# Earlier loads at the two phase boundaries: first attention key, value and query loads, first FFN-phase tile loads, and the buffers behind them

A Trainium2 kernel in raw Bass, reviewed for correctness before it was run.

## The reference

~~~python
import numpy as np
import jax
import jax.numpy as jnp
def _softmax(x, axis=-1):
    return jax.nn.softmax(x, axis=axis)
def _gelu(x):
    return jax.nn.gelu(x, approximate=True)
def _silu(x):
    return jax.nn.silu(x)
def _sigmoid(x):
    return jax.nn.sigmoid(x)
def _layernorm(x, axis=-1, eps=1e-05):
    m = jnp.mean(x, axis=axis, keepdims=True)
    v = jnp.var(x, axis=axis, keepdims=True)
    return (x - m) / jnp.sqrt(v + eps)
def _scatter_add(tgt, idx, src, axis=0):
    return tgt.at[idx].add(src)
def _segment_sum(src, seg, n):
    return jax.ops.segment_sum(src, seg, n)
kernel_name = 'mk_seq_postln_d1_jaxref_r4_e78b05'
def setup_inputs(seed: int=0):
    np.random.seed(seed)
    _w = jnp.asarray
    def _L0_attn_setup():
        import jax, jax.numpy as jnp
        import numpy as np
        DIM = 256
        HEADS = 16
        HEAD_DIM = DIM // HEADS
        COLLAPSE_THRESHOLD = 0.27
        SHARPNESS = 15.0
        LN_EPS = 1e-05
        NORM_EPS = 1e-12
        def _layernorm(x, gamma, beta):
            mu = jnp.mean(x, axis=-1, keepdims=True)
            var = jnp.mean(jnp.square(x - mu), axis=-1, keepdims=True)
            return (x - mu) * jax.lax.rsqrt(var + LN_EPS) * gamma + beta
        def _l2_normalize(x):
            n = jnp.sqrt(jnp.sum(jnp.square(x), axis=-1, keepdims=True))
            return x / jnp.maximum(n, NORM_EPS)
        key = jax.random.key(seed)
        ks = jax.random.split(key, 9)
        B, T = (2, 512)
        s = 1.0 / np.sqrt(DIM)
        sh = 1.0 / np.sqrt(HEAD_DIM)
        return {'x': jax.random.normal(ks[0], (B, T, DIM), dtype=jnp.float32), 'w_q': jax.random.normal(ks[1], (DIM, DIM), dtype=jnp.float32) * s, 'w_k': jax.random.normal(ks[2], (DIM, DIM), dtype=jnp.float32) * s, 'w_v': jax.random.normal(ks[3], (DIM, DIM), dtype=jnp.float32) * s, 'g_q': jax.random.normal(ks[4], (HEAD_DIM,), dtype=jnp.float32) * sh, 'g_k': jax.random.normal(ks[5], (HEAD_DIM,), dtype=jnp.float32) * sh, 'w_o': jax.random.normal(ks[6], (DIM, DIM), dtype=jnp.float32) * s, 'b_o': jnp.zeros((DIM,), dtype=jnp.float32), 'gamma': jnp.ones((DIM,), dtype=jnp.float32), 'beta': jnp.zeros((DIM,), dtype=jnp.float32)}
    _L0_attn_in = _L0_attn_setup()
    def _L0_ffn_setup():
        import jax, jax.numpy as jnp
        import numpy as np
        BLOCK = 16
        _GRID = jnp.array([0.0, 0.5, 1.0, 1.5, 2.0, 3.0, 4.0, 6.0], dtype=jnp.float32)
        _MID = jnp.array([0.25, 0.75, 1.25, 1.75, 2.5, 3.5, 5.0], dtype=jnp.float32)
        def fp4_quant_dequant(x):
            shape = x.shape
            xb = x.reshape(shape[:-1] + (shape[-1] // BLOCK, BLOCK))
            scale = jnp.max(jnp.abs(xb), axis=-1, keepdims=True) / 6.0
            scale = jnp.maximum(scale, jnp.float32(1e-12))
            xn = xb / scale
            idx = jnp.searchsorted(_MID, jnp.abs(xn))
            q = _GRID[idx] * jnp.sign(xn) * scale
            return q.reshape(shape)
        def fp4_linear(x, w):
            xq = fp4_quant_dequant(x)
            wq = fp4_quant_dequant(w)
            return jnp.einsum('bsk,nk->bsn', xq, wq)
        key = jax.random.key(seed)
        k1, k2, k3, k4 = jax.random.split(key, 4)
        H, I = (256, 704)
        x = jax.random.normal(k1, (4, 1024, H), dtype=jnp.float32)
        w_gate = jax.random.normal(k2, (I, H), dtype=jnp.float32) * 0.02
        w_up = jax.random.normal(k3, (I, H), dtype=jnp.float32) * 0.02
        w_down = jax.random.normal(k4, (H, I), dtype=jnp.float32) * 0.02
        return {'x': x, 'w_gate': w_gate, 'w_up': w_up, 'w_down': w_down}
    _L0_ffn_in = _L0_ffn_setup()
    _d = {'L0_attn_x': _L0_attn_in['x'], 'L0_attn_w_q': _L0_attn_in['w_q'], 'L0_attn_w_k': _L0_attn_in['w_k'], 'L0_attn_w_v': _L0_attn_in['w_v'], 'L0_attn_g_q': _L0_attn_in['g_q'], 'L0_attn_g_k': _L0_attn_in['g_k'], 'L0_attn_w_o': _L0_attn_in['w_o'], 'L0_attn_b_o': _L0_attn_in['b_o'], 'L0_attn_gamma': _L0_attn_in['gamma'], 'L0_attn_beta': _L0_attn_in['beta'], 'L0_ffn_w_gate': _L0_ffn_in['w_gate'], 'L0_ffn_w_up': _L0_ffn_in['w_up'], 'L0_ffn_w_down': _L0_ffn_in['w_down']}
    _x0 = _d['L0_attn_x']
    _d['L0_attn_x'] = jax.random.normal(jax.random.fold_in(jax.random.key(seed), 1), (2, 4096, 256), dtype=_x0.dtype)
    del _x0
    return _d
def reference(L0_attn_x, L0_attn_w_q, L0_attn_w_k, L0_attn_w_v, L0_attn_g_q, L0_attn_g_k, L0_attn_w_o, L0_attn_b_o, L0_attn_gamma, L0_attn_beta, L0_ffn_w_gate, L0_ffn_w_up, L0_ffn_w_down):
    def _L0_attn_ref(x, w_q, w_k, w_v, g_q, g_k, w_o, b_o, gamma, beta):
        import jax, jax.numpy as jnp
        import numpy as np
        DIM = 256
        HEADS = 16
        HEAD_DIM = DIM // HEADS
        COLLAPSE_THRESHOLD = 0.27
        SHARPNESS = 15.0
        LN_EPS = 1e-05
        NORM_EPS = 1e-12
        def _layernorm(x, gamma, beta):
            mu = jnp.mean(x, axis=-1, keepdims=True)
            var = jnp.mean(jnp.square(x - mu), axis=-1, keepdims=True)
            return (x - mu) * jax.lax.rsqrt(var + LN_EPS) * gamma + beta
        def _l2_normalize(x):
            n = jnp.sqrt(jnp.sum(jnp.square(x), axis=-1, keepdims=True))
            return x / jnp.maximum(n, NORM_EPS)
        B, T, D = x.shape
        x_norm = _layernorm(x, gamma, beta)
        q = (x_norm @ w_q).reshape(B, T, HEADS, HEAD_DIM).transpose(0, 2, 1, 3)
        k = (x_norm @ w_k).reshape(B, T, HEADS, HEAD_DIM).transpose(0, 2, 1, 3)
        v = (x @ w_v).reshape(B, T, HEADS, HEAD_DIM).transpose(0, 2, 1, 3)
        q = _l2_normalize(q)
        k = _l2_normalize(k)
        align = jnp.einsum('bhqd,bhkd->bhqk', q, k)
        resonance = 0.5 + 0.5 * jnp.tanh((align - COLLAPSE_THRESHOLD) * SHARPNESS)
        gate_q = 0.25 + 0.75 * jax.nn.sigmoid(jnp.einsum('bhtd,d->bht', q, g_q))
        gate_k = 0.25 + 0.75 * jax.nn.sigmoid(jnp.einsum('bhtd,d->bht', k, g_k))
        modulation = resonance * gate_q[..., :, None] * gate_k[..., None, :]
        fused = jnp.einsum('bhqk,bhkd->bhqd', modulation, v)
        fused = fused.transpose(0, 2, 1, 3).reshape(B, T, HEADS * HEAD_DIM)
        return fused @ w_o + b_o
    def _L0_ffn_ref(x, w_gate, w_up, w_down):
        import jax, jax.numpy as jnp
        import numpy as np
        BLOCK = 16
        _GRID = jnp.array([0.0, 0.5, 1.0, 1.5, 2.0, 3.0, 4.0, 6.0], dtype=jnp.float32)
        _MID = jnp.array([0.25, 0.75, 1.25, 1.75, 2.5, 3.5, 5.0], dtype=jnp.float32)
        def fp4_quant_dequant(x):
            shape = x.shape
            xb = x.reshape(shape[:-1] + (shape[-1] // BLOCK, BLOCK))
            scale = jnp.max(jnp.abs(xb), axis=-1, keepdims=True) / 6.0
            scale = jnp.maximum(scale, jnp.float32(1e-12))
            xn = xb / scale
            idx = jnp.searchsorted(_MID, jnp.abs(xn))
            q = _GRID[idx] * jnp.sign(xn) * scale
            return q.reshape(shape)
        def fp4_linear(x, w):
            xq = fp4_quant_dequant(x)
            wq = fp4_quant_dequant(w)
            return jnp.einsum('bsk,nk->bsn', xq, wq)
        gate = fp4_linear(x, w_gate)
        y = fp4_linear(x, w_up)
        h = jax.nn.silu(gate) * y
        return fp4_linear(h, w_down)
    x = L0_attn_x
    x = _layernorm(x + _L0_attn_ref(x, L0_attn_w_q, L0_attn_w_k, L0_attn_w_v, L0_attn_g_q, L0_attn_g_k, L0_attn_w_o, L0_attn_b_o, L0_attn_gamma, L0_attn_beta), axis=-1)
    x = _layernorm(x + _L0_ffn_ref(x, L0_ffn_w_gate, L0_ffn_w_up, L0_ffn_w_down), axis=-1)
    return x
_drawn_inputs = setup_inputs
def setup_inputs(seed=0):
    import zlib
    import numpy as np
    out = dict(_drawn_inputs(seed))
    spreads = {'L0_attn_b_o': (0.0, 0.8), 'L0_attn_gamma': (1.0, 0.2), 'L0_attn_beta': (0.0, 0.1)}
    factors = {}
    for name, (base, spread) in spreads.items():
        noise = np.random.default_rng([zlib.crc32(name.encode()), seed]).standard_normal(out[name].shape)
        drawn = base * np.exp(spread * noise) if base else spread * noise
        out[name] = jnp.asarray(drawn.astype(out[name].dtype))
    for name, factor in factors.items():
        out[name] = (out[name] * factor).astype(out[name].dtype)
    return out
~~~

## The kernel before

This version passed the check below.

Parts that the change does not touch are left out, as marked.

~~~python
from contextlib import ExitStack
import numpy as np
import concourse.bass as bass
from concourse import mybir
F32 = mybir.dt.float32
BF16 = mybir.dt.bfloat16
I32 = mybir.dt.int32
ALU = mybir.AluOpType
ACT = mybir.ActivationFunctionType
AX_X = mybir.AxisListType.X
P = 128
B, T, D = 2, 4096, 256
H, HD = 16, 16
F = 704
DC = D // P
BLK = 512
TB = BLK // P
NBLK = B * T // BLK
QB = T // BLK
KT = T // P
HG = 4
NG = H // HG
NS = TB * 2 * H
NUNIT = B * NG * QB
NT = B * T // P
FT_FULL = F // P
FR = F - FT_FULL * P
FH = F // 2
NW = 2 * FT_FULL + 1
SHARP, THRESH = 15.0, 0.27
LN_EPS, NORM_EPS, QUANT_EPS = 1e-5, 1e-12, 1e-12
RSQRT_SEED = float(0x5F3759DF)
EXPONENT = 0x7F800000
ROUNDER = 1.5 * 2.0 ** 22
TIE_DOWN = 1.0 - 2.0 ** -22
PAIRS = [(0, 0), (0, 1), (0, 2), (1, 0), (1, 1), (2, 0)]
KROWS = HD * len(PAIRS)
CHUNK = 8
NCH = KT // CHUNK
GROUPS = [4, 3, 3, 3, 4, 3, 3, 3, 3, 3] * 4
BANK = (0, 4)
SUM_BANK = 7
NGRP = len(GROUPS)
FIRST = [sum(GROUPS[:g]) for g in range(NGRP)]
SBUFS = 4
assert sum(GROUPS) == KT * HG and NGRP % SBUFS == 0 and min(GROUPS) == 3
def quads_with(g):
    end = FIRST[g] + GROUPS[g]
    return range(FIRST[g] // HG, end // HG)
PT_BANKS = (7, 0, 1, 2, 7, 3)
GT_BANK = 3
WEIGHT_LOADS = 9
FFN_LOADS = 5
A_CHAIN = 14
C_CHAIN = 22
RING = 8
# ... lines 57 to 71 left out
def build(nc, x, w_q, w_k, w_v, g_q, g_k, w_o, b_o, gamma, beta, w_gate, w_up, w_down, out):
    qd = nc.dram_tensor("q_parts", [B, 3, D, T], BF16).ap()
    kd = nc.dram_tensor("k_parts", [B, 3, D, T], BF16).ap()
    gqd = nc.dram_tensor("q_gates", [B, H, T], F32).ap()
    vd = nc.dram_tensor("v_gated", [B, NG, P, KT, HG * HD], F32).ap()
    fd = nc.dram_tensor("fused_t", [B, D, T], F32).ap()
# ... lines 78 to 80 left out
    with ExitStack() as ctx:
        def sb(name, shape, dt=F32):
            return ctx.enter_context(nc.sbuf_tensor(name, shape, dt))
        def sem(name):
            return ctx.enter_context(nc.semaphore(name))
        ps = ctx.enter_context(nc.psum_tensor("ps", [P, 8, 512], F32))
        idf = sb("idf", [P, P])
        idb = sb("idb", [P, P], BF16)
        wqk = sb("wqk", [P, DC, 2 * D])
        wv = sb("wv", [P, DC, D])
        wo = sb("wo", [P, DC, D])
        wdot = sb("wdot", [P, DC, 2 * H])
        wtmp = sb("wtmp", [P, 2 * D])
        gqk = sb("gqk", [P, 2, HD])
        gam = sb("gam", [P, DC])
        bet = sb("bet", [P, DC])
        bo = sb("bo", [P, D])
        wgu = sb("wgu", [P, NW, D])
        wdn = sb("wdn", [P, DC, F])
        wguT = sb("wguT", [P, DC, 2 * F])
        wdnT = sb("wdnT", [P, FT_FULL + 1, D])
        s_w = sem("s_w")
        s_ffn = sem("s_ffn")
        s_id0 = sem("s_id0")
        s_id = sem("s_id")
        s_wdot = sem("s_wdot")
        dve_step = sem("dve_step")
        dve_pass = sem("dve_pass")
        room = sb("room", [P, 8192])
        room2 = sb("room2", [P, SBUFS * 4 * BLK])
        def carve(base, at, shape, dt=F32):
            words = int(np.prod(shape)) // (4 // mybir.dt.size(dt))
            ap = base[:, at:at + words]
            if dt != F32:
                ap = ap.bitcast(dt)
            names = "abc"[:len(shape)]
            if len(shape) > 1:
                ap = ap.rearrange(f"p ({' '.join(names)}) -> p {' '.join(names)}", **dict(zip(names, shape)))
            return ap
        qk = carve(room, 0, [2, TB, 2 * D])
        sq = carve(room, 4096, [TB, 2 * D])
        xin = carve(room, 6144, [2, TB * D])
        part = [carve(room2, 1024 * m, [TB, 2 * D], BF16) for m in range(3)]
        pt = carve(room2, 3072, [12, BLK], BF16)
        xh = sb("xh", [P, TB, D])
        st = sb("st", [P, TB, 6])
        mv = sb("mv", [P, TB, 2])
        xnT = sb("xnT", [P, DC, BLK])
        xT = sb("xT", [P, DC, BLK])
        vz = sb("vz", [P, 2, TB, D + 2 * H])
        gT = sb("gT", [H, BLK])
        gate = sb("gate", [P, TB, 2 * H])
        sm = sb("sm", [P, 6, NS + TB])
        a_x = [sem("a_x0"), sem("a_x1")]
        a_xh = sem("a_xh")
        a_tr = sem("a_tr")
        a_xnT = sem("a_xnT")
        a_xT = sem("a_xT")
        a_qkv = sem("a_qkv")
        a_ev = sem("a_ev")
        a_ss = sem("a_ss")
        a_z = sem("a_z")
        a_sig = sem("a_sig")
        a_gate = sem("a_gate")
        a_qn = sem("a_qn")
        a_hi = sem("a_hi")
        a_r1 = sem("a_r1")
        a_mid = sem("a_mid")
        a_lo = sem("a_lo")
        a_vg = sem("a_vg")
        a_pt = sem("a_pt")
        a_gt = sem("a_gt")
        a_evA = sem("a_evA")
        a_evD = sem("a_evD")
        a_gT = sem("a_gT")
        a_out = [sem(f"a_out{r}") for r in range(6)]
        a_outg = sem("a_outg")
        a_outv = sem("a_outv")
        ks = room[0:KROWS, :].bitcast(BF16).rearrange("p (h t) -> p h t", h=HG)
        res = carve(room2, 0, [SBUFS, 4, BLK])
        vt = sb("vt", [P, KT * HG * HD + HD])
        qn = sb("qn", [KROWS, HG, BLK], BF16)
        qs = sb("qs", [KROWS, HG, BLK], BF16)
        gqb = sb("gqb", [P, BLK])
        fs = sb("fs", [P, BLK])
        b_k = [sem(f"b_k{c}") for c in range(NCH)]
        b_v = [sem(f"b_v{c}") for c in range(NCH)]
        b_qn = sem("b_qn")
        b_q = sem("b_q")
        b_sc = sem("b_sc")
        b_act = sem("b_act")
        b_pv = sem("b_pv")
        b_ev = sem("b_ev")
        b_gq = sem("b_gq")
        b_st = sem("b_st")
        w_q_done = sem("w_q_done")
        xr = carve(room, 0, [4, D])
        x1 = carve(room, 1024, [RING, D])
        ft = carve(room, 3072, [2, DC, P])
        xq = carve(room, 3584, [D])
        xqT = carve(room, 3840, [2, DC, P])
        xo = carve(room, 4352, [2, D])
        sg = carve(room, 4864, [F])
        hb = carve(room2, 0, [2, F])
        hq = carve(room2, 2 * F, [F])
        hqT = carve(room2, 3 * F, [FT_FULL + 1, P])
        x_xn = carve(room2, 3 * F + 768, [D])
        x_e = carve(room2, 3 * F + 1024, [D])
        x_t = carve(room2, 3 * F + 1280, [D])
        x_s = sb("x_s", [P, 2, 2, D // 16])
        q_xn = sb("q_xn", [P, F])
        q_e = sb("q_e", [P, F])
        q_t = sb("q_t", [P, F])
        q_s = sb("q_s", [P, 2, 2, F // 16])
        cs = sb("cs", [P, 16])
        lnc = sb("lnc", [P, 5, 2])
        lst = sb("lst", [P, 2, 6])
        lmv = sb("lmv", [P, 2, 2])
        c_xl = [sem(f"c_xl{i}") for i in range(4)]
        c_f = [sem(f"c_f{i}") for i in range(2)]
        c_xb = sem("c_xb")
        c_P = sem("c_P")
        c_r = sem("c_r")
        c_ln = sem("c_ln")
        c_x1 = sem("c_x1")
        c_xinv = sem("c_xinv")
        c_xxn = sem("c_xxn")
        c_xe = sem("c_xe")
        c_xa = sem("c_xa")
        c_xt = sem("c_xt")
        c_xq = sem("c_xq")
        c_X = sem("c_X")
        c_xT = sem("c_xT")
        c_Gg = sem("c_Gg")
        c_Gu = sem("c_Gu")
        c_sg = sem("c_sg")
        c_su = sem("c_su")
        c_hinv = sem("c_hinv")
        c_hxn = sem("c_hxn")
        c_he = sem("c_he")
        c_ha = sem("c_ha")
        c_ht = sem("c_ht")
        c_hq = sem("c_hq")
        c_H = sem("c_H")
        c_hT = sem("c_hT")
        c_D = sem("c_D")
        c_fin = sem("c_fin")
        c_out = sem("c_out")
        c_st = [sem(f"c_st{i}") for i in range(2)]
        c_wt = sem("c_wt")
        c_wev = sem("c_wev")
        def wait(eng, s, v):
            if not isinstance(v, int) or v > 0:
                eng.wait_ge(s, v)
        def bank16(b):
            return ps[:, b, :].bitcast(BF16)
        block = ctx.enter_context(nc.Block())
        def a_steps(fori, step):
            for k in range(4):
                step(k, k % 2)
            with fori(2, NBLK // 2 - 1) as r:
                for par in range(2):
                    step(2 * r + par, par)
            for k in range(NBLK - 2, NBLK + 2):
                step(k, k % 2)
        def c_steps(fori, step, before=lambda first, r: None):
            lo, hi = RING, NT - 4
            for s in range(-3, lo):
                step(s, s % 4)
            with fori(lo // 4, hi // 4) as r:
                before(True, r - lo // 4)
                for q in range(4):
                    step(4 * r + q, q)
            before(False, (hi - lo) // 4)
            for s in range(hi, NT + 3):
                step(s, s % 4)
        def has(k, lo, hi):
            return not isinstance(k, int) or lo <= k < hi
        @block.sync
        def _(sp):
            def rows(w):
                return w.rearrange("(c p) n -> p c n", p=P)
            nf = FT_FULL * P
            sp.dma_start(xin[:, 0].rearrange("p (t d) -> p t d", t=TB), x_blk[0]).then_inc(a_x[0], 16)
            sp.dma_start(gam[:, :], gamma.rearrange("(c p) -> p c", p=P),
                         allow_slow_non_contiguous=True).then_inc(s_w, 16)
            sp.dma_start(bet[:, :], beta.rearrange("(c p) -> p c", p=P),
                         allow_slow_non_contiguous=True).then_inc(s_w, 16)
            sp.dma_start(wqk[:, :, 0:D], rows(w_q)).then_inc(s_w, 16)
            sp.dma_start(wqk[:, :, D:2 * D], rows(w_k)).then_inc(s_w, 16)
            sp.dma_start(wv[:, :, :], rows(w_v)).then_inc(s_w, 16)
            for m, g in enumerate((g_q, g_k)):
                sp.dma_start(gqk[:, m, :], g.rearrange("(a d) -> a d", a=1).to_broadcast([P, HD])).then_inc(s_w, 16)
            sp.dma_start(wo[:, :, :], rows(w_o)).then_inc(s_w, 16)
            sp.dma_start(bo[:, :], b_o.rearrange("(a d) -> a d", a=1).to_broadcast([P, D])).then_inc(s_w, 16)
            sp.dma_start(xin[:, 1].rearrange("p (t d) -> p t d", t=TB), x_blk[1]).then_inc(a_x[1], 16)
            for i, w in enumerate((w_gate, w_up)):
                sp.dma_start(wgu[:, i * FT_FULL:(i + 1) * FT_FULL, :], rows(w[0:nf, :])).then_inc(s_ffn, 16)
                sp.dma_start(wgu[i * FR:(i + 1) * FR, NW - 1, :], w[nf:F, :]).then_inc(s_ffn, 16)
            sp.dma_start(wdn[:, :, :], rows(w_down)).then_inc(s_ffn, 16)
            def a_step(k, par):
                m, n = k - 2, k - 1
                if has(k + 2, 0, NBLK):
                    wait(sp, a_tr, 2 * (k + 1))
                    sp.dma_start(xin[:, par].rearrange("p (t d) -> p t d", t=TB), x_blk[k + 2]).then_inc(a_x[par], 16)
                def parts(r):
                    if r in (2, 5):
                        wait(sp, a_evD, 2 * m + r // 3 + 1)
                    else:
                        wait(sp, a_evA, 4 * m + r - r // 3 + 1)
                    dst = (qd, kd)[r % 2][m // QB, r // 2, :, bass.ds((m % QB) * BLK, BLK)]
                    sp.dma_start(dst.rearrange("(c r) t -> r c t", r=P), pt[:, 2 * r:2 * r + 2, :])\
                      .then_inc(a_out[r], 16)
                if has(m, 0, NBLK):
                    parts(0)
                    wait(sp, a_gT, m + 1)
                    sp.dma_start(gqd[m // QB, :, bass.ds((m % QB) * BLK, BLK)], gT[:, :]).then_inc(a_outg, 16)
                    parts(1)
                    parts(2)
                if has(n, 0, NBLK):
                    wait(sp, a_vg, n + 1)
                    for g in range(NG):
                        sp.dma_start(vd[n // QB, g, :, bass.ds((n % QB) * TB, TB), :],
                                     vz[:, 1 - par, :, g * HG * HD:(g + 1) * HG * HD]).then_inc(a_outv, 16)
                if has(m, 0, NBLK):
                    parts(3)
                    parts(4)
                    parts(5)
            a_steps(sp.Fori, a_step)
            for r in range(6):
                sp.wait_ge(a_out[r], 16 * NBLK)
            sp.wait_ge(a_outg, 16 * NBLK)
            sp.wait_ge(a_outv, 16 * NG * NBLK)
            def load_chunk(j, c):
                tk, vw = CHUNK * P, CHUNK * HG * HD
                b, g = j // NG, j % NG
                for m, (pk, _) in enumerate(PAIRS):
                    sp.dma_start(ks[m * HD:(m + 1) * HD, :, c * tk:(c + 1) * tk],
                                 kd[b, pk, bass.ds(g * HG * HD, HG * HD), c * tk:(c + 1) * tk]
                                 .rearrange("(h d) t -> d h t", d=HD)).then_inc(b_k[c], 16)
                sp.dma_start(vt[:, c * vw:(c + 1) * vw],
                             vd[b, g, :, c * CHUNK:(c + 1) * CHUNK, :].rearrange("p k e -> p (k e)"))\
                  .then_inc(b_v[c], 16)
            for c in range(NCH):
                load_chunk(0, c)
            with sp.Fori(1, B * NG) as j:
                for c in range(NCH):
                    sp.wait_ge(b_pv, (j * QB - 1) * KT + (c + 1) * CHUNK)
                    load_chunk(j, c)
            def load_tile(k, q4):
                b, i = k // KT, k % KT
                wait(sp, c_r, k - 3)
                sp.dma_start(xr[:, q4], x_tile[k]).then_inc(c_xl[q4], 16)
                wait(sp, c_P, k - 1)
                sp.dma_start(ft[:, q4 % 2], fd[b, :, bass.ds(i * P, P)].rearrange("(c r) t -> r c t", r=P))\
                  .then_inc(c_f[q4 % 2], 16)
            def store_tile(k, q4):
                wait(sp, c_out, k + 1)
                sp.dma_start(out_tile[k], xo[:, q4 % 2]).then_inc(c_st[q4 % 2], 16)
            sp.wait_ge(b_st, 16 * HG * NUNIT)
            for k in range(8):
                load_tile(k, k % 4)
            with sp.Fori(0, NT // 4 - 2) as r:
                for q in range(4):
                    store_tile(4 * r + q, q)
                    load_tile(4 * r + 8 + q, q)
            for k in range(NT - 8, NT):
                store_tile(k, k % 4)
            for q in range(2):
                sp.wait_ge(c_st[q], 16 * (NT // 2))
        @block.gpsimd
        def _(pool):
            pool.memset(idf[:, :], 0.0).then_inc(s_id0, 1)
            pool.wait_ge(s_id0, 1)
            pool.affine_select(out=idf[:, :], in_=idf[:, :], compare_op=ALU.not_equal, fill=1.0, base=0,
                               pattern=[[-1, P]], channel_multiplier=1).then_inc(s_id0, 1)
            pool.wait_ge(s_id0, 2)
            pool.tensor_copy(idb[:, :], idf[:, :]).then_inc(s_id, 1)
            pool.memset(vt[:, KT * HG * HD:], 0.0).then_inc(b_ev, 1)
            def a_step(k, par):
                n, par = k - 1, 1 - par
                if not has(n, 0, NBLK):
                    return
                v = vz[:, par, :, 0:D].rearrange("p t (h d) -> p t h d", d=HD)
                wait(pool, a_gate, n + 1)
                pool.tensor_tensor(v, v, bcast(gate[:, :, H:2 * H], HD), ALU.mult).then_inc(a_vg, 1)
                wait(pool, a_mid, n + 1)
                wait(pool, a_pt, 6 * n)
                pool.tensor_tensor(part[2], qk[:, par], part[1], ALU.subtract).then_inc(a_lo, 1)
            a_steps(pool.Fori, a_step)
            def load_q(u):
                b, g, i = u // (NG * QB), (u // QB) % NG, u % QB
                for m, (_, pq) in enumerate(PAIRS):
                    pool.dma_start(qn[m * HD:(m + 1) * HD, :, :],
                                   qd[b, pq, bass.ds(g * HG * HD, HG * HD), bass.ds(i * BLK, BLK)]
                                   .rearrange("(h d) t -> d h t", d=HD)).then_inc(b_qn, 16)
            for r in range(6):
                pool.wait_ge(a_out[r], 16 * NBLK)
            pool.wait_ge(a_outg, 16 * NBLK)
            load_q(0)
            with pool.Fori(0, NUNIT) as u:
                b, g, i = u // (NG * QB), (u // QB) % NG, u % QB
                pool.wait_ge(b_q, u + 1)
                load_q((u + 1) % NUNIT)
                pool.wait_ge(b_ev, u + 1)
                for h in range(HG):
                    pool.dma_start(gqb[32 * h:32 * h + 32, :],
                                   gqd[b, bass.ds(g * HG + h, 1), bass.ds(i * BLK, BLK)]
                                   .to_broadcast([32, BLK])).then_inc(b_gq, 16)
                pool.wait_ge(b_ev, u + 2)
                for h in range(HG):
                    pool.dma_start(fd[b, bass.ds((g * HG + h) * HD, HD), bass.ds(i * BLK, BLK)],
                                   fs[32 * h:32 * h + HD, :]).then_inc(b_st, 16)
                pool.wait_ge(b_st, 16 * HG * (u + 1))
            def blocks(a):
                return a.rearrange("p (n e) -> p n e", e=16)
            def c_step(s, q4):
                kx, kh = s + 1, s - 1
                if has(kx, 0, NT):
                    wait(pool, c_xinv, kx + 1)
                    wait(pool, c_xt, kx)
                    pool.tensor_tensor(blocks(x_xn), blocks(x1[:, kx % RING]),
                                       bcast(x_s[:, (q4 + 1) % 2, 1], 16), ALU.mult).then_inc(c_xxn, 1)
                if has(kh, 0, NT):
                    wait(pool, c_hinv, kh + 1)
                    wait(pool, c_ht, kh)
                    pool.tensor_tensor(blocks(q_xn[:, :]), blocks(hb[:, (q4 + 1) % 2]),
                                       bcast(q_s[:, (q4 + 1) % 2, 1], 16), ALU.mult).then_inc(c_hxn, 1)
                if has(kx, 0, NT):
                    wait(pool, c_xt, kx + 1)
                    wait(pool, c_X, kx)
                    pool.tensor_tensor(blocks(xq), blocks(x_t), bcast(x_s[:, (q4 + 1) % 2, 0], 16),
                                       ALU.mult).then_inc(c_xq, 1)
                k, q = s + 3, (q4 + 3) % 4
                if has(k, 0, NT):
                    wait(pool, c_xl[q], 16 * (k // 4 + 1))
                    pool.tensor_tensor(xr[:, q], xr[:, q], bo[:, :], ALU.add).then_inc(c_xb, 1)
                if has(kh, 0, NT):
                    wait(pool, c_ht, kh + 1)
                    wait(pool, c_H, kh)
                    pool.tensor_tensor(blocks(hq), blocks(q_t[:, :]), bcast(q_s[:, (q4 + 1) % 2, 0], 16),
                                       ALU.mult).then_inc(c_hq, 1)
            c_steps(pool.Fori, c_step)
        @block.scalar
        def _(act):
            def a_step(k, par):
                n, m = k - 1, k - 2
                def parts(r):
                    if has(m, 0, NBLK):
                        wait(act, a_pt, 6 * m + r + 1)
                        wait(act, a_out[r], 16 * m)
                        act.copy(pt[:, 2 * r:2 * r + 2, :], bank16(PT_BANKS[r])).then_inc(a_evA, 1)
                def tile(t):
                    if has(k, 0, NBLK):
                        wait(act, a_qkv, TB * k + t + 1)
                        if t == 0:
                            wait(act, a_lo, k - 1)
                            wait(act, a_outv, 16 * NG * (k - 1))
                            wait(act, a_ss, k)
                        b = 4 + t % 2
                        act.copy(qk[:, par, t], ps[:, b, :])
                        act.activation(sq[:, t], ps[:, b, :], ACT.Square)
                        act.copy(vz[:, par, t], ps[:, 6, 0:D + 2 * H]).then_inc(a_ev, 1)
                if has(k, 0, NBLK):
                    wait(act, a_tr, 2 * (k + 1))
                    wait(act, a_qkv, TB * k)
                    act.copy(xT[:, :, :], ps[:, 2:4, :]).then_inc(a_xT, 1)
                parts(0)
                tile(0)
                if has(m, 0, NBLK):
                    wait(act, a_gt, m + 1)
                    wait(act, a_outg, 16 * m)
                    act.copy(gT[:, :], ps[0:H, GT_BANK, :]).then_inc(a_gT, 1)
                parts(1)
                tile(1)
                if has(n, 0, NBLK):
                    wait(act, a_z, n + 1)
                    act.activation(sm[:, 5, 0:NS], sm[:, 4, 0:NS], ACT.Sigmoid).then_inc(a_sig, 1)
                if has(n, 0, NBLK):
                    wait(act, a_qn, n + 1)
                    wait(act, a_pt, 6 * n - 4)
                    act.copy(part[0], qk[:, 1 - par]).then_inc(a_hi, 1)
                tile(2)
                parts(3)
                parts(4)
                tile(3)
                if has(n, 0, NBLK):
                    wait(act, a_r1, n + 1)
                    wait(act, a_pt, 6 * n - 2)
                    wait(act, a_lo, n)
                    act.copy(part[1], qk[:, 1 - par]).then_inc(a_mid, 1)
            a_steps(act.Fori, a_step)
            with act.Fori(0, NUNIT) as u:
                for g in range(NGRP):
                    n, b = GROUPS[g], BANK[g % 2]
                    act.wait_ge(b_sc, u * NGRP + g + 1)
                    act.activation(res[:, g % SBUFS, 0:n, :], ps[:, b:b + n, :], ACT.Sigmoid,
                                   scale=2 * SHARP, bias=-2 * SHARP * THRESH).then_inc(b_act, 1)
            act.wait_ge(c_wt, 1)
            flat = ps[:, :, :].rearrange("p b n -> p (b n)")
            wd = wdnT[:, :, :].rearrange("p j n -> p (j n)")
            act.copy(wd[:, 0:FT_FULL * D], flat[:, 0:FT_FULL * D])
            act.copy(wd[0:FR, FT_FULL * D:], flat[0:FR, FT_FULL * D:(FT_FULL + 1) * D]).then_inc(c_wev, 1)
            for c in range(DC):
                act.wait_ge(c_wt, 2 + c)
                o, nf = (3 * 512, 0)[c], FT_FULL * P
                act.copy(wguT[:, c, 0:nf], flat[:, o:o + nf])
                act.copy(wguT[:, c, F:F + nf], flat[:, o + nf:o + 2 * nf])
                act.copy(wguT[:, c, nf:F], flat[:, o + 2 * nf:o + 2 * nf + FR])
                act.copy(wguT[:, c, F + nf:], flat[:, o + 2 * nf + FR:o + 2 * F]).then_inc(c_wev, 1)
            def rounders(e, ready, k, done):
                wait(act, ready, k + 1)
                act.activation(e, e, ACT.Relu, scale=ROUNDER, bias=-ROUNDER).then_inc(done, 1)
            def c_step(s, q4):
                if has(s + 1, 0, NT):
                    rounders(x_e, c_xe, s + 1, c_xa)
                if has(s, 0, NT):
                    wait(act, c_Gg, s + 1)
                    wait(act, c_su, s)
                    act.activation(sg.rearrange("p (a n) -> p a n", a=2), ps[:, 2:4, 0:FH],
                                   ACT.Silu).then_inc(c_sg, 1)
                k = s - 2
                if has(k, 0, NT):
                    wait(act, c_H, k + 1)
                    wait(act, c_D, k)
                    act.copy(hqT[:, 0:FT_FULL, :].rearrange("p j n -> p (j n)"),
                             flat[:, 6 * 512:6 * 512 + FT_FULL * P])
                    act.copy(hqT[0:FR, FT_FULL, :],
                             flat[0:FR, 6 * 512 + FT_FULL * P:6 * 512 + (FT_FULL + 1) * P]).then_inc(c_hT, 1)
                k = s + 1
                if has(k, 0, NT):
                    wait(act, c_X, k + 1)
                    wait(act, c_Gu, k - 1)
                    act.copy(xqT[:, (q4 + 1) % 2].rearrange("p c n -> p (c n)"), ps[:, 0, D:2 * D]).then_inc(c_xT, 1)
                if has(s - 1, 0, NT):
                    rounders(q_e[:, :], c_he, s - 1, c_ha)
                wait(act, c_ln, s + 3)
                k = s + 2
                if has(k, 0, NT):
                    xk = x1[:, k % RING]
                    act.activation(xk, xk, ACT.Identity, scale=lnc[:, 1, 0:1], bias=lnc[:, 4, 0:1]).then_inc(c_x1, 1)
                k = s - 3
                if has(k, 0, NT):
                    o = xo[:, (q4 + 1) % 2]
                    act.activation(o, o, ACT.Identity, scale=lnc[:, 1, 1:2], bias=lnc[:, 4, 1:2]).then_inc(c_out, 1)
            c_steps(act.Fori, c_step)
        @block.vector
        def _(dve):
            chain = Chain(dve, dve_step)
            mark, need, after = chain.mark, chain.need, chain.after
            def rsqrt(y, v, ha, t):
                dve.tensor_scalar(ha, v, -0.5, None, ALU.mult)
                after(dve.tensor_scalar(y.bitcast(I32), v.bitcast(I32), -0.5, RSQRT_SEED, ALU.mult, ALU.add))
                for _ in range(3):
                    after(dve.tensor_tensor(t, y, y, ALU.mult))
                    after(dve.tensor_tensor(t, t, ha, ALU.mult))
                    after(dve.scalar_tensor_tensor(out=y, in0=t, scalar=1.5, in1=y, op0=ALU.add, op1=ALU.mult))
            def quantize(dst, src, w):
                nb = w // 16
                s3, xn3, t3 = (a.rearrange("p (n e) -> p n e", e=16) for a in (src, q_xn[:, 0:w], q_t[:, 0:w]))
                scale, inv = q_s[:, 0, 0, 0:nb], q_s[:, 0, 1, 0:nb]
                xn, e, t = q_xn[:, 0:w], q_e[:, 0:w], q_t[:, 0:w]
                after(dve.tensor_reduce(scale, s3, AX_X, ALU.max, apply_absolute_value=True))
                after(dve.tensor_scalar(scale, scale, 1 / 6, QUANT_EPS, ALU.mult, ALU.max))
                after(dve.reciprocal(inv, scale))
                after(dve.tensor_scalar(inv, inv, TIE_DOWN, None, ALU.mult))
                after(dve.tensor_tensor(xn3, s3, bcast(inv, 16), ALU.mult))
                after(dve.tensor_scalar(e.bitcast(I32), xn.bitcast(I32), EXPONENT, None, ALU.bitwise_and))
                after(dve.tensor_scalar(e, e, ROUNDER, ROUNDER, ALU.mult, ALU.max))
                after(dve.tensor_tensor(t, xn, e, ALU.add))
                after(dve.tensor_tensor(t, t, e, ALU.subtract))
                return dve.tensor_tensor(dst.rearrange("p (n e) -> p n e", e=16), t3, bcast(scale, 16), ALU.mult)
            dve.wait_ge(s_w, 16 * WEIGHT_LOADS)
            for c in range(DC):
                after(dve.tensor_tensor(wtmp.rearrange("p (m h d) -> p m h d", m=2, d=HD),
                                        wqk[:, c, :].rearrange("p (m h d) -> p m h d", m=2, d=HD),
                                        gqk[:, :, :].unsqueeze(2).to_broadcast([P, 2, H, HD]), ALU.mult))
                dve.tensor_reduce(wdot[:, c, :], wtmp.rearrange("p (n d) -> p n d", d=HD),
                                  AX_X, ALU.add).then_inc(s_wdot, 1)
                dve.wait_ge(s_wdot, c + 1)
            def inverse_roots(k, par, n):
                K, N = has(k, 0, NBLK), has(n, 0, NBLK)
                c0, c1 = (0 if N else NS), (NS + TB if K else NS)
                if K:
# ... lines 565 to 592 left out
            def a_step(k, par):
                n, m, other = k - 1, k - 2, 1 - par
                if has(k, 0, NBLK):
                    wait(dve, a_tr, 2 * k + 1)
                    wait(dve, a_qkv, TB * k)
                    for c in range(DC):
                        ins = dve.tensor_scalar(xnT[:, c, :], ps[:, c, :], gam[:, c:c + 1], bet[:, c:c + 1],
                                                ALU.mult, ALU.add)
                    ins.then_inc(a_xnT, 1)
# ... lines 602 to 611 left out
                def parts(r):
                    if has(m, 0, NBLK):
                        wait(dve, a_pt, 6 * m + r + 1)
                        wait(dve, a_out[r], 16 * m)
                        dve.tensor_copy(pt[:, 2 * r:2 * r + 2, :], bank16(PT_BANKS[r])).then_inc(a_evD, 1)
                parts(2)
# ... lines 618 to 643 left out
            for n in range(DC + NW):
                rows, w = (wdn[:, n, :], F) if n < DC else (wgu[:, n - DC, :], D)
                quantize(rows, rows, w).then_inc(w_q_done, 1)
                dve.wait_ge(w_q_done, n + 1)
            with dve.Fori(0, NUNIT) as u:
                dve.wait_ge(b_qn, 16 * len(PAIRS) * (u + 2))
                dve.wait_ge(b_sc, (u + 1) * NGRP)
                dve.tensor_copy(qs[:, :, :], qn[:, :, :]).then_inc(b_q, 1)
                dve.wait_ge(b_gq, 16 * HG * (u + 1))
                dve.wait_ge(b_pv, (u + 1) * KT)
                dve.tensor_tensor(fs[:, :], ps[:, SUM_BANK, :], gqb[:, :], ALU.mult).then_inc(b_ev, 1)
            def c_step(s, q4):
                kx, kl, kh, kf = s + 1, s + 2, s - 1, s - 3
                X, L, HH, FI, S = (has(k, 0, NT) for k in (kx, kl, kh, kf, s))
# ... lines 658 to 699 left out
                LN = L or FI
# ... lines 701 to 767 left out
                if has(kr, 0, NT):
                    wait(dve, c_P, kr + 1)
                    wait(dve, c_xb, kr + 1)
                    wait(dve, c_xT, kr - 1)
                    dve.tensor_tensor(x1[:, kr % RING], ps[:, 0, 0:D], xr[:, (q4 + 3) % 4], ALU.add)\
                       .then_inc(c_r, 1)
                if HH:
# ... lines 775 to 792 left out
        def _(pe):
            def a_step(k, par):
                m = k - 2
                K, M = has(k, 0, NBLK), has(m, 0, NBLK)
                def parts(r):
                    if not M:
                        return
                    if r % 2 == 0:
                        wait(pe, (a_hi, a_mid, a_lo)[r // 2], m + 1)
                    if r == 3 and K:
                        wait(pe, a_xT, k + 1)
# ... lines 804 to 822 left out
                def tile(t):
                    if K:
                        tok = slice(t * P, (t + 1) * P)
                        wait(pe, a_ev, TB * k + t - 1)
                        for c in range(DC):
                            pe.matmul(ps[:, 4 + t % 2, :], xnT[:, c, tok], wqk[:, c, :], start=c == 0, stop=c == DC - 1)
                        wait(pe, a_ev, TB * k + t)
                        for c in range(DC):
                            pe.matmul(ps[:, 6, D:D + 2 * H], xnT[:, c, tok], wdot[:, c, :],
                                      start=c == 0, stop=c == DC - 1)
                        if t == 0:
                            wait(pe, a_xT, k + 1)
                        for c in range(DC):
                            ins = pe.matmul(ps[:, 6, 0:D], xT[:, c, tok], wv[:, c, :], start=c == 0, stop=c == DC - 1)
                        ins.then_inc(a_qkv, 1)
                if M:
# ... lines 839 to 875 left out
            def scores(g, keys_in):
                for i in range(GROUPS[g]):
                    kt, h = divmod(FIRST[g] + i, HG)
                    if h == 0 and kt % CHUNK == 0:
                        pe.wait_ge(b_k[kt // CHUNK], 16 * len(PAIRS) * keys_in)
# ... lines 881 to 883 left out
            def sums(kt, keys_in):
                if kt % CHUNK == 0:
                    pe.wait_ge(b_v[kt // CHUNK], 16 * keys_in)
                if kt % CHUNK == CHUNK - 1 and kt < KT - 1:
                    pe.wait_ge(b_v[kt // CHUNK + 1], 16 * keys_in)
                for h in range(HG):
                    n = kt * HG + h
                    g = max(i for i in range(NGRP) if FIRST[i] <= n)
                    ins = pe.matmul(ps[32 * h:32 * h + 32, SUM_BANK, :], vt[:, n * HD:n * HD + 32],
# ... lines 893 to 900 left out
            scores(1, 1)
            with pe.Fori(0, NUNIT) as u:
                here = u // QB + 1
                nxt = (u + 1) % NUNIT // QB + 1
                for g in range(NGRP):
                    pe.wait_ge(b_act, u * NGRP + g + 1)
# ... lines 907 to 932 left out
            def c_step(s, q4):
# ... lines 934 to 953 left out
                if has(kp, 0, NT):
                    wait(pe, c_f[1 - q2], 16 * (kp // 2 + 1))
                    wait(pe, c_r, kp)
                    for c in range(DC):
                        ins = pe.matmul(ps[:, 0, 0:D], ft[:, 1 - q2, c, :], wo[:, c, :], start=c == 0, stop=c == DC - 1)
                    ins.then_inc(c_P, 1)
                kx = s + 1
# ... lines 961 to 975 left out
_INS = ["L0_attn_x", "L0_attn_w_q", "L0_attn_w_k", "L0_attn_w_v", "L0_attn_g_q", "L0_attn_g_k", "L0_attn_w_o",
        "L0_attn_b_o", "L0_attn_gamma", "L0_attn_beta", "L0_ffn_w_gate", "L0_ffn_w_up", "L0_ffn_w_down"]
def kernel(**inputs):
# ... lines 979 to 982 left out
    for name in _INS:
        a = np.ascontiguousarray(inputs[name])
        arrays[f"in_{name}_dram"] = a
        args.append(nc.dram_tensor(f"in_{name}_dram", a.shape, mybir.dt.from_np(a.dtype), kind="ExternalInput").ap())
    args.append(nc.dram_tensor("out_0_dram", (B, T, D), F32, kind="ExternalOutput").ap())
# ... lines 988 to 991 left out
~~~

## The change

The change shortens the idle stretches between the projection, attention and FFN phases. The first key, value and query loads read only batch 0, so they now start while the last projection block's stores are still in flight, and the scalar engine takes over the wait that protects `pt` before `res` is written there. The residual and fused tiles `xr` and `ft` move out of `room`, which holds the keys during attention, into the idle `xT` and `xnT`. The first tile loads can then be issued once batch 0's fused rows are stored.

~~~diff
--- before.py
+++ after.py
@@ -173,11 +173,11 @@
         b_ev = sem("b_ev")
         b_gq = sem("b_gq")
         b_st = sem("b_st")
         w_q_done = sem("w_q_done")
-        xr = carve(room, 0, [4, D])
+        xr = carve(xT[:, :, :].rearrange("p c n -> p (c n)"), 0, [4, D])
         x1 = carve(room, 1024, [RING, D])
-        ft = carve(room, 3072, [2, DC, P])
+        ft = carve(xnT[:, :, :].rearrange("p c n -> p (c n)"), 0, [2, DC, P])
         xq = carve(room, 3584, [D])
         xqT = carve(room, 3840, [2, DC, P])
         xo = carve(room, 4352, [2, D])
         sg = carve(room, 4864, [F])
@@ -306,12 +306,8 @@
                     parts(3)
                     parts(4)
                     parts(5)
             a_steps(sp.Fori, a_step)
-            for r in range(6):
-                sp.wait_ge(a_out[r], 16 * NBLK)
-            sp.wait_ge(a_outg, 16 * NBLK)
-            sp.wait_ge(a_outv, 16 * NG * NBLK)
             def load_chunk(j, c):
                 tk, vw = CHUNK * P, CHUNK * HG * HD
                 b, g = j // NG, j % NG
                 for m, (pk, _) in enumerate(PAIRS):
@@ -320,10 +316,17 @@
                                  .rearrange("(h d) t -> d h t", d=HD)).then_inc(b_k[c], 16)
                 sp.dma_start(vt[:, c * vw:(c + 1) * vw],
                              vd[b, g, :, c * CHUNK:(c + 1) * CHUNK, :].rearrange("p k e -> p (k e)"))\
                   .then_inc(b_v[c], 16)
+            for r in range(6):
+                sp.wait_ge(a_out[r], 16 * (NBLK - 1))
+            sp.wait_ge(a_outv, 16 * NG * NBLK)
+            sp.wait_ge(a_lo, NBLK)
             for c in range(NCH):
                 load_chunk(0, c)
+            for r in range(6):
+                sp.wait_ge(a_out[r], 16 * NBLK)
+            sp.wait_ge(a_outg, 16 * NBLK)
             with sp.Fori(1, B * NG) as j:
                 for c in range(NCH):
                     sp.wait_ge(b_pv, (j * QB - 1) * KT + (c + 1) * CHUNK)
                     load_chunk(j, c)
@@ -336,11 +339,12 @@
                   .then_inc(c_f[q4 % 2], 16)
             def store_tile(k, q4):
                 wait(sp, c_out, k + 1)
                 sp.dma_start(out_tile[k], xo[:, q4 % 2]).then_inc(c_st[q4 % 2], 16)
-            sp.wait_ge(b_st, 16 * HG * NUNIT)
+            sp.wait_ge(b_st, 16 * HG * NUNIT // B)
             for k in range(8):
                 load_tile(k, k % 4)
+            sp.wait_ge(b_st, 16 * HG * NUNIT)
             with sp.Fori(0, NT // 4 - 2) as r:
                 for q in range(4):
                     store_tile(4 * r + q, q)
                     load_tile(4 * r + 8 + q, q)
@@ -374,11 +378,13 @@
                     pool.dma_start(qn[m * HD:(m + 1) * HD, :, :],
                                    qd[b, pq, bass.ds(g * HG * HD, HG * HD), bass.ds(i * BLK, BLK)]
                                    .rearrange("(h d) t -> d h t", d=HD)).then_inc(b_qn, 16)
             for r in range(6):
+                pool.wait_ge(a_out[r], 16 * (NBLK - 1))
+            load_q(0)
+            for r in range(6):
                 pool.wait_ge(a_out[r], 16 * NBLK)
             pool.wait_ge(a_outg, 16 * NBLK)
-            load_q(0)
             with pool.Fori(0, NUNIT) as u:
                 b, g, i = u // (NG * QB), (u // QB) % NG, u % QB
                 pool.wait_ge(b_q, u + 1)
                 load_q((u + 1) % NUNIT)
@@ -469,8 +475,10 @@
                     wait(act, a_pt, 6 * n - 2)
                     wait(act, a_lo, n)
                     act.copy(part[1], qk[:, 1 - par]).then_inc(a_mid, 1)
             a_steps(act.Fori, a_step)
+            for r in range(6):
+                act.wait_ge(a_out[r], 16 * NBLK)
             with act.Fori(0, NUNIT) as u:
                 for g in range(NGRP):
                     n, b = GROUPS[g], BANK[g % 2]
                     act.wait_ge(b_sc, u * NGRP + g + 1)
~~~

## The check

The check is the build for the chip, then a run in the instruction-level simulator with its race detector on. The run must end, and the outputs must be finite and agree with the reference within bounds. The ways it can end:

A. it passes
B. a data race: two accesses to the same memory (SBUF, PSUM or DRAM) that nothing orders, a PSUM bank conflict among them
C. a semaphore race: a wait that different increments can meet, or an increment or clear that is not ordered with a wait and can change what the wait sees
D. deadlock or hang: instructions wait on each other for ever, whether the build finds the cycle, the simulator stops, or the run times out
E. NaN or inf turns up in an output or on the way
F. wrong values: finite, but they differ from the reference by more than the check allows
G. a read of memory that was never written or still holds another tile's data, or an access out of bounds
H. the build refuses the kernel: no space, an operand or instruction that the hardware rules do not allow, or a check of the builder such as low-precision accumulation
I. the chip stops the program with an error

## The review, before the run

Constants: NBLK=16, QB=8, KT=32, NG=4, NUNIT=64, HG=4.

**`room`: `ks` over `qk`, `sq`, `xin`.** `load_chunk(0, c)` now starts before the last stores land, so the old full `a_out` wait no longer protects `room`.
- SP has by then run `parts(0..5)` for m=15. It has therefore waited for `a_evA` up to 64, `a_evD` up to 32 and `a_gT` at 16.
- Those waits cover the ends of the ACT and DVE phase-A streams. PE is covered through `a_pt`.
- Pool's last read of `qk` is the subtract into `part[2]`, covered by `sp.wait_ge(a_lo, NBLK)`.
- The last `xin` and `sq` reads lie upstream of that same chain. Safe.

**DRAM `kd`, `qd`, `vd`.** The early loads read batch 0, written by blocks 0 to 7.
- `a_out[r] >= 16 * (NBLK - 1)` = 240 covers blocks 0 to 14. The only store still in flight writes batch 1, which is disjoint.
- `vd` keeps its full wait, `16 * NG * NBLK`.
- Query loads after `load_q(0)`, and all `gqd` loads, still follow the full waits.

**Can 240 be reached by a mixture of stores?** The Trainium skill's DMA page warns that two DMAs in flight on one semaphore can satisfy a wait before the first has landed. Here store 15 needs its `pt` copy, and that copy waits for `a_out[r]` at `16 * m` = 240 on ACT or DVE. Store 15 is issued only after stores 0 to 14 have finished, so the value 240 has one meaning.

**`room2`: `res` over `part` and `pt`.** `pt` occupies words 3072 to 6143, and `res` covers all 8192. The first key loads no longer wait for the last `pt` stores. The only phase-B writer is ACT, and the new `act.wait_ge(a_out[r], 16 * NBLK)` for all six r precedes its loop. PE's reads of `part` precede those stores through `a_pt`. Safe.

**PSUM at the start of attention.** The first score matmul waits on `b_k[0]`. Those DMAs follow SP's waits on `a_evA`, `a_evD` and `a_gT`, so the `PT_BANKS` and `GT_BANK` are evacuated. Banks 4 to 6 were evacuated earlier under `a_ev`. No collision.

**`xr` in `xT`, `ft` in `xnT`.** `xr` needs 4·256 = 1024 words and `xT` has 2·512 = 1024. `ft` needs 512 of 1024. The flattened views are ordinary 2-D fp32 access patterns for `carve`. The visible uses of `xT` and `xnT` are all in phase A. The load follows `b_st`, which follows `b_ev`, `b_pv` and PE's earlier program, so the old reads are finished.

**`b_st` at half.** `16 * HG * NUNIT // B` = 2048, which is 32 units and exactly batch 0. Pool ends each unit with `pool.wait_ge(b_st, 16 * HG * (u + 1))`, so unit 32 cannot contribute early. Tiles 0 to 7 read `fd[0]`, and later stores write `fd[1]`. The full wait of 4096 precedes every further load.

**Did phase C lose an ordering it used?** `c_f` and `c_xl` no longer imply that attention has ended.
- DVE writes `x1` only after `c_P`, which PE raises after all its `ks` reads.
- Pool and ACT writes into `room` and `room2` descend from DVE or PE phase-C work.
- Bank 7 is rewritten for `hqT` only after DVE's own phase-C steps, so its last `SUM_BANK` read is past.
- `c_f` of tiles 0 and 1 never implied `c_wev`, so nothing is lost there.

**Progress.** SP issues tiles 0 and 1 and `xr` 2, then blocks on `c_P >= 1`. By then every key load has been issued, so attention does not need SP. PE can start phase C with tile 0 already loaded. DMA counts on `b_k`, `b_v`, `b_qn`, `c_f` and `c_xl` are unchanged.

**Numerics.** The arithmetic is untouched.

Least trusted place: the handover of `room` before the last `a_out`, because unshown DVE and PE lines also touch it. SP's waits on the final evacuations close it.

Chances: A 0.90, B 0.05, C 0.015, D 0.01, E 0.003, F 0.007, G 0.005, H 0.008, I 0.002.

Forecast: A

## The result

The version passed the check.

## Which parts matter

Each of these was run through the same check:

- the change without its part at lines 310 to 313 (from `for r in range(6):`) of the kernel before: passed the check
- the change without its part at lines 324 to 326 (from `for c in range(NCH):`) of the kernel before: passed the check
- the change without its part at lines 340 to 343 (from `sp.wait_ge(b_st, 16 * HG * NUNIT)`) of the kernel before: passed the check

## Why

The change holds because every moved load keeps a wait covering the bytes it touches. Most of those waits are met twice, once by name and once through a chain.

**The key loads into `room`.** SP issues the last block's stores only after its waits on `a_evA` and `a_evD` inside `parts`. Each `pt` copy waits for `a_out[r]` at `16 * m`, which is 240 for m=15. SP has therefore seen 15 stores of each kind finish before it reaches `load_chunk(0, c)`. The copy for r=4 needs `a_pt`. The printed PE line waits on `(a_hi, a_mid, a_lo)[r // 2]` at `m + 1`, so it needs Pool's last read of `qk`, `a_lo` at 16. For `vd`, ACT waits for `a_outv` at `16 * NG * (k - 1)`, 896 at k=15, which covers blocks 0 to 13 and so all of batch 0.

For the first loads, the new SP waits thus repeat what the chain gives. The run without the part at lines 324 to 326 bears this out. The old waits were deleted there, the new ones were absent, and it passed.

That run leaves one question open. On the printed lines, only SP's `sp.wait_ge(a_outv, 16 * NG * NBLK)` waits for the last two blocks' `vd` stores, which `load_chunk(j, c)` reads for batch 1. Why the run without it was clean is not shown. It may rest on lines left out or on how the simulator treats one queue. It is no reason to drop the wait.

**`res` over `pt`.** One slot of `res` is 2048 words. `pt` occupies words 3072 to 6143, so it lies under slots 1 and 2. Group 1 has three score tiles and writes words 2048 to 3583, which reaches the first 512 words of `pt`. Formerly the scores could not exist before all stores had landed, because the keys were loaded after them. Now no full `a_out` wait stands before the first key loads. `act.wait_ge(a_out[r], 16 * NBLK)` states the order on the engine that writes. A version without it was not run.

**The query load.** `load_q(0)` reads batch 0 of `qd`. Pool waits for 240 on each `a_out[r]`. The sixteenth store of a kind cannot start before the first fifteen have finished, so 240 cannot be a mixture. The later loads and `gqd` come behind the full waits.

**The first tile loads.** `16 * HG * NUNIT // B` is 2048, the stores of units 0 to 31, all with b=0. Pool ends each unit with `pool.wait_ge(b_st, 16 * HG * (u + 1))`, so unit 32 adds nothing before 2048. Tiles 0 to 7 read only `fd[0]`. The run with the old position of this wait also passed, so the early issue is optional for correctness.

**`xr` and `ft`.** They need 1024 and 512 words; `xT` and `xnT` hold 1024 each. Left in `room` they would lie under `ks`, since the loads now overlap attention. A tile load would then overwrite keys PE still reads. That version was not run.

**Progress.** SP waits for `c_P` at 1 when loading `ft` for tile 2. PE raises it after its attention loop. All key loads stand earlier in SP's code, and tiles 0 and 1 are already issued, so PE does not need SP in return.

The run that kept the old waits at lines 310 to 313 passed too. No run shown fails, so none proves which line is indispensable.

## On a chip

The Trainium skill's DMA page says that two DMAs on one queue are not ordered and that only a full completion count means the data has landed. The complete version waits for the full count of every store that its moved loads read, but the clean run without SP's `a_outv` wait should not be carried over to a chip. Whether the earlier loads save time is shown by nothing here.

## The review in hindsight

The forecast was right. The step that decided it was tying 240 on `a_out[r]` to exactly 15 finished stores, through the wait on `16 * m` before each `pt` copy, together with the check that blocks 8 to 15 belong to batch 1. Setting `res` against `pt` and finding the new ACT wait closed the other overlap.

One finer point: the review says Pool's last read of `qk` is "covered by `sp.wait_ge(a_lo, NBLK)`". True, but PE's wait on `a_lo` before the last transposes already reaches SP through `a_pt` and `a_evA`. The same holds for the 240 waits. The run without these SP waits passed, which agrees with the chain; naming them as a protection was no error. The `vd` wait is the one whose redundancy the printed lines do not show.

## What to carry to other kernels

When a load is moved ahead of a full wait, list everything that wait ordered as a side effect, including writes by other engines into buffers that share the bytes, and give each its own wait. A partial count on a semaphore that several DMAs raise names the earlier ones only if no later DMA can add to it before they have finished, so look for the wait that enforces this. A run that passes without a wait shows either that the wait is implied or not needed there, or that the check did not see the need; follow the chain before removing it.
